# Attention layer with base feed-forward and top-two routed experts

A Trainium2 kernel in raw Bass, and a series of changes to it. Each change is traced through the code, then its result is given.

The kernel projects 16 tiles of 128 normalised tokens to queries, keys, values and gate logits, ranks eight experts per token on the vector engine, and scatters each token's row to two slots of `xd` by indirect DMA. The PE then runs 55 feed-forward tiles (16 base, 39 expert) as a software pipeline of `x_T`, `up`, `h_T` and `down`, with weights and activations split into high and low parts. The sync engine loads tiles into the two halves of `xt_in` and stores result rows, the scalar and vector engines evacuate PSUM, and Pool splits expert weights into the four slots of `ring` and refills a slot once `f_y` shows its old expert is finished. Attention over 32 units starts in the gaps of the last 16 tiles, and an output phase combines everything. Explicit semaphores with per-tile counts make the order between engines.

## The inputs

The reference program's inputs, by name, type and shape:

~~~text
L0_attn_x: float32 [2, 1024, 256]
L0_attn_W_attn: float32 [256, 576]
L0_attn_W_out: float32 [1024, 256]
L0_attn_b_out: float32 [256]
L0_ffn_gate_w: float32 [256, 8]
L0_ffn_base_gate_up: float32 [256, 1024]
L0_ffn_base_down: float32 [512, 256]
L0_ffn_expert_gate_up: float32 [8, 256, 1024]
L0_ffn_expert_down: float32 [8, 512, 256]
~~~

## The kernel

This version passes the check below. Parts that the changes do not touch are left out, as marked.

~~~python
from contextlib import ExitStack
import concourse.bass as bass
import concourse.mybir as mybir
P = 128
B, L, D = 2, 1024, 256
NH, NKV, DK, DV = 16, 4, 16, 64
E, I = 8, 512
TOK = B * L
NT = TOK // P
TB = L // P
KC = D // P
IC = I // P
NHK = NH + NKV
QK_COLS = NHK * DK
VG_COLS = NKV * DV + E
XTILES = 2 * NT + E - 1
NF = NT + XTILES
ROWS = NF * P
RING = 4
TAIL = 16
ST = 64
MCOL = 48
PAIRS = NH // 2
GROUPS = B * NKV
QH = 512
QT = QH // P
UNITS = GROUPS * 2 * (L // QH)
EPS = 1e-5
SCALE = DK ** -0.5
C_ID, C_TRI, C_COS, C_SIN = 0, 128, 256, 384
C_TIE = 512
C_THR = C_TIE + E * E
C_TIX = C_THR + NT
C_ALL = C_TIX + XTILES
def build(nc, x, w_attn, w_out, b_out, gate_w, base_gu, base_dn, exp_gu, exp_dn, consts, out):
    F32, F32R, I32 = mybir.dt.float32, mybir.dt.float32r, mybir.dt.int32
    ALU, ACT, AX = mybir.AluOpType, mybir.ActivationFunctionType, mybir.AxisListType
    ds = bass.ds
    ctx = ExitStack()
    with ctx:
        def sb(name, shape, dt=F32):
            return ctx.enter_context(nc.sbuf_tensor(name, shape, dt))
        def sb_both(name, shape):
            with nc.sbuf_tensor(name + "_r", shape, F32R) as as_r:
                pass
            return sb(name, shape), as_r
        def sem(name):
            return ctx.enter_context(nc.semaphore(name))
        xd = nc.dram_tensor("xd", (ROWS, D), F32, kind="Internal").ap()
        yd = nc.dram_tensor("yd", (ROWS, D), F32, kind="Internal").ap()
        qd = nc.dram_tensor("qd", ((GROUPS + 1) * 2 * L, P), F32, kind="Internal").ap()
        kd = nc.dram_tensor("kd", ((GROUPS // 2 + 1) * L, 2 * ST), F32, kind="Internal").ap()
        vd = nc.dram_tensor("vd", ((GROUPS // 2 + 1) * L, 2 * DV), F32, kind="Internal").ap()
        cd = nc.dram_tensor("cd", ((UNITS + 1) * P, QH), F32, kind="Internal").ap()
# ... lines 55 to 63 left out
        GU, DN = KC * 2 * I, IC * D
        WS = GU + DN
# ... lines 66 to 112 left out
        std = sb("std", [P, NT])
        rstd = sb("rstd", [P, NT])
        mpart = sb("mpart", [P, 2, QT * 2 * 2])
        lg = sb("lg", [P, NT, E])
        r_gt = sb("r_gt", [P, NT * E * E])
        r_eq = sb("r_eq", [P, NT * E * E])
        rank = sb("rank", [P, NT, E])
        sel = sb("sel", [P, 3, NT, E])
        tmp = sb("tmp", [P, NT, E])
        best = sb("best", [P, 2, NT])
        wts = sb("wts", [P, 4, NT])
        cum = sb("cum", [P, 2, 8 + NT, E])
        cumt = sb("cumt", [P, 2, 4 + E])
        ntl = sb("ntl", [P, E])
        slotf = sb("slotf", [P, NT, E])
        posf = sb("posf", [P, 2, NT])
        pos = sb("pos", [P, 2, NT], I32)
        etf = sb("etf", [P, XTILES])
        nought = sb("nought", [P, 1])
        eslot = sb("eslot", [P, XTILES], I32)
        eready = sb("eready", [P, XTILES], I32)
        efree = sb("efree", [P, E - RING], I32)
        ps_s = [ctx.enter_context(nc.psum_tensor(f"ps_s{i}", [P, 2 * 512], F32)) for i in range(2)]
        ps = [ctx.enter_context(nc.psum_tensor(f"ps{i}", [P, 512], F32)) for i in range(4, 8)]
        bank = [ps_s[0][:, 0:512], ps_s[0][:, 512:1024], ps_s[1][:, 0:512], ps_s[1][:, 512:1024]] + [p[:, :] for p in ps]
        ps_ctx, ps_misc = bank[6], bank[7]
        s_cst, s_win, s_wbase, s_bias = sem("cst_in"), sem("w_in_in"), sem("w_base_in"), sem("bias_in")
        s_wexp = [sem(f"w_expert_in{i}") for i in range(E)]
        w_free, w_hi, w_split, b_hi, b_split = sem("w_place_free"), sem("w_high_parts"), sem("w_expert_split"), sem("w_base_high"), sem("w_base_split")
        r_tab, f_xtl, f_htl = sem("r_tables_ready"), sem("f_xT_low_ready"), sem("f_hT_low_ready")
        s_x = [sem(f"x_in{i}") for i in range(4)]
        s_mem = sem("constants_set")
        s_zero = sem("scratch_zeroed")
        s_bn, s_mv, s_veps, s_std, s_rstd = sem("bn_done"), sem("mv_done"), sem("veps_done"), sem("std_done"), sem("rstd_done")
        a_xn = sem("a_xn_ready")
        a_xl = sem("a_xn_tile")
        a_xtp, a_xt = sem("a_xT_in_psum"), sem("a_xT_ready")
        a_qk, a_vg = sem("a_qk_in_psum"), sem("a_vg_in_psum")
        a_vev = sem("a_v_evacuated")
# ... lines 152 to 165 left out
        t_p1, t_red, t_negm = sem("t_pass1_in_psum"), sem("t_pass1_reduced"), sem("t_negmax_ready")
        t_s, t_e, t_pv = sem("t_scores_in_psum"), sem("t_exp_done"), sem("t_pv_done")
        t_add, t_sum, t_cev = sem("t_probs_added"), sem("t_probs_summed"), sem("t_ctx_evacuated")
        t_rd, t_nrm = sem("t_den_inverted"), sem("t_ctx_normalised")
        t_cst = [sem(f"t_ctx_stored{i}") for i in range(2)]
        t_set = sem("t_standin_set")
        o_w = sem("o_w_in")
        o_in = [sem(f"o_tile_in{i}") for i in range(2)]
        o_ct = [sem(f"o_ctx_in{i}") for i in range(4)]
        o_y = [sem(f"o_rows_picked{i}") for i in range(4)]
        o_mm, o_f, o_done = sem("o_in_psum"), sem("o_chain"), sem("o_ready")
        o_st = [sem(f"o_stored{i}") for i in range(2)]
        PRO = [(-3, "T1"), (-3, "K0"), (-3, "K1"), (-3, "K2"), (-3, "K3"), (-2, "T1"), (-1, "T1"), (-1, "T2")]
        SLOT = {"T1": 0, "K0": 1, "K2": 1, "DEN": 3, "T2": 5, "K1": 6, "K3": 6}
        BODY = []
# ... lines 181 to 183 left out
        def misc_index(it, lu, name):
            if it is None:
                return PRO.index((lu, name)) if lu < 0 else len(PRO) + 4 * len(BODY)
            return it * len(BODY) + (len(PRO) + BODY.index((lu, name)))
        def before_unit(it, lu):
            if it is None:
                return {-2: 5, -1: 6}[lu]
            if lu == 0:
                return it * len(BODY) + len(PRO)
            return misc_index(it, lu - 1, "K3" if lu % 4 == 2 else "T2") + 1
        def misc_before(it, lu, m):
            return it * len(BODY) + (len(PRO) + len([n for l, n in BODY if l < lu or (l == lu and SLOT[n] <= 2 * m)]))
        FILL_BANK = [4, 5, 7, 4, 5, 4, 7, 5]
        FILL_AGO = [3, 2, 4, 3, 3, 2, 4, 3]
        def misc_of(lu, slot):
            return [n for l, n in BODY if l == lu and SLOT[n] == slot]
        def at(it, lu, per, plus=0):
            return per * lu + plus if it is None else it * (8 * per) + (per * lu + plus)
        YS_ALL = [16 + 16 * ((NF + 1 - h) // 2) for h in range(2)]
        def base_part(q):
            third = slice(q * DN, (q + 1) * DN) if q < 2 else slice(0, DN)
            low = slice(third.start + (GU if q < 2 else DN), third.stop + (GU if q < 2 else DN))
            raw, w = (base_gu_raw, base_gu_w) if q < 2 else (base_dn_raw, base_dn_w)
            return raw[:, low], w[:, third], w[:, low]
# ... lines 208 to 216 left out
        def _(sp):
# ... lines 218 to 224 left out
            for b in range(B):
# ... lines 226 to 228 left out
                with sp.Fori(0, TB // 2) as i:
                    for h in range(2):
                        t = i * 2 + (b * TB + h)
                        row = i * (2 * P) + h * P
                        sp.wait_ge(a_vev, t + 1)
                        sp.dma_start(vb[ds(row, P), :, :], v_out[:, h, :].rearrange("p (c d) -> p c d", c=NKV // 2)).then_inc(a_qst[h], 16)
                        sp.wait_ge(a_lo, 2 * t + 2)
                        sp.dma_start(qb[ds(row, P), :, :], stack[:, h, 0:NH, :].rearrange("p (c e) k -> p c (e k)", c=PAIRS)).then_inc(a_qst[h], 16)
                        sp.dma_start(kb[ds(row, P), :, :], stack[:, h, NH:NHK, :].rearrange("p (c e) k -> p c (e k)", e=2)).then_inc(a_qst[h], 16)
            def load_base(n, h):
                sp.wait_ge(f_xtp, n - 1)
                sp.dma_start(xt_in[:, h:h + 1, :], xs[:, ds(n, 1), :]).then_inc(f_xl[h], 16)
            def load_x(n, h):
                sp.wait_ge(f_xtp, n - 1)
                sp.dma_start(xt_in[:, h, :], xd[ds(n * P, P), :]).then_inc(f_xl[h], 16)
            def store_y(n, h):
                sp.wait_ge(f_ye, n + 1)
                sp.dma_start(yd[ds(n * P, P), :], y_sb[:, h, :]).then_inc(f_ys[h], 16)
            load_base(2, 0)
            with sp.Fori(0, (NT - 4) // 2) as i:
                for h in range(2):
                    n = i * 2 + (1 + h)
                    load_base(n + 2, (1 + h) % 2)
                    store_y(n - 1, h)
            load_base(NT - 1, 1)
            store_y(NT - 4, 0)
            sp.wait_ge(s_disp, 16 * 2 * NT)
            def move_xy(steps, n0):
                with sp.Fori(0, steps // 2) as i:
                    for h in range(2):
                        n = i * 2 + (n0 + h)
                        load_x(n + 2, (n0 + h) % 2)
                        store_y(n - 1, (n0 + h + 1) % 2)
            move_xy(20, NT - 2)
            def load_q(v, r):
                sp.dma_start(q_nat[:, r, :, :], qd[ds(v * QH, QH), :].rearrange("(t p) c -> p t c", p=P)).then_inc(t_q[r], 16)
            def load_k(it, g):
                sp.dma_start(k_nat[:, :, ST:2 * ST],
                             kd[ds(it * L + g // 2 * L, L), g % 2 * ST:(g % 2 + 1) * ST].rearrange("(t p) c -> p t c", p=P)).then_inc(t_k, 16)
            def load_v(it, g):
                sp.dma_start(v_nat[:, g % 2, :, :],
                             vd[ds(it * L + g // 2 * L, L), g % 2 * DV:(g % 2 + 1) * DV].rearrange("(t p) c -> p t c", p=P)).then_inc(t_v[g % 2], 16)
            for h in range(2):
                sp.wait_ge(a_qst[h], 16 + 48 * (NT // 2))
            sp.wait_ge(s_zero, 16 * 7)
            sp.wait_ge(f_xtp, NT)
            for v in range(4):
# ... lines 276 to 287 left out
            with sp.Fori(0, UNITS // 8) as it:
                for lu in range(8):
# ... lines 290 to 297 left out
                    sp.wait_ge(t_nrm, at(it, lu, 1, 3))
                    sp.dma_start(cd[ds(at(it, lu, 1) * P, P), :], ctx_nrm[:, (lu + 1) % 2, :]).then_inc(t_cst[(lu + 1) % 2], 16)
            xo = x.rearrange("b (t p) d -> (b t) p d", p=P)
            for t in range(NT):
# ... lines 302 to 319 left out
        def _(pool):
            nc.gpsimd.memset(zero[:, :], 0.0).then_inc(s_mem, 1)
            nc.gpsimd.memset(ones[:, :], 1.0).then_inc(s_mem, 1)
            nc.gpsimd.memset(stack[:, :, :, MCOL:], 0.0).then_inc(s_mem, 1)
            pool.wait_ge(s_mem, 3)
            nc.gpsimd.memset(stack[:, :, NH:, MCOL:MCOL + 1], 1.0).then_inc(s_mem, 1)
            nc.gpsimd.memset(cum[:, :, :, :], 0.0).then_inc(s_mem, 1)
            nc.gpsimd.memset(cumt[:, :, :], 0.0).then_inc(s_mem, 1)
            nc.gpsimd.memset(nought[:, :], 0.0).then_inc(s_mem, 1)
            pool.wait_ge(s_mem, 7)
            pool.wait_ge(a_xn, 2)
            for t in range(2):
                nc.gpsimd.tensor_scalar(xt_in[:, t, :], xs[:, t, :], 1.0, 0.0, ALU.mult, ALU.add).then_inc(a_xl, 1)
            for b in range(B):
                with pool.Fori(0, TB // 2 - b) as i:
                    for h in range(2):
                        t = i * 2 + (b * TB + h)
                        pool.wait_ge(a_xtp, t + 1)
                        pool.wait_ge(a_xn, t + 3)
                        nc.gpsimd.tensor_tensor(xt_in[:, h:h + 1, :], xs[:, ds(t + 2, 1), :], zero[:, :].unsqueeze(1), ALU.add).then_inc(a_xl, 1)
                        pool.wait_ge(a_hi, 2 * t + 2)
                        nc.gpsimd.tensor_tensor(stack[:, h, 0:NH, 2 * DK:3 * DK].bitcast(F32R), roped[:, h, 0:NH, :],
# ... lines 342 to 351 left out
            for t in range(2):
                pool.wait_ge(a_xtp, NT - 1 + t)
                nc.gpsimd.tensor_scalar(xt_in[:, t, :], xs[:, t, :], 1.0, 0.0, ALU.mult, ALU.add).then_inc(a_xl, 1)
            def split(e):
                o = e % RING * 2 * WS
                hi, lo, raw = ring[:, o:o + WS], ring[:, o + WS:o + 2 * WS], big[:, o + WS:o + 2 * WS]
                pool.wait_ge(s_wexp[e], 32)
                nc.gpsimd.tensor_scalar(hi, raw, 1.0, 0.0, ALU.mult, ALU.add).then_inc(w_hi, 1)
                pool.wait_ge(w_hi, e + 1)
                nc.gpsimd.tensor_tensor(lo, raw, hi.bitcast(F32), ALU.subtract).then_inc(w_split, 1)
            for e in range(RING):
                split(e)
            pool.wait_ge(s_zero, 16 * 7)
            pool.wait_ge(r_pos, 2)
            for t in range(NT):
                for s in range(2):
                    pool.indirect_dma_start(xd, bass.IndirectOffsetOnAxis(ap=pos[:, s, t:t + 1], axis=0),
                                            xs[:, t, :], None).then_inc(s_disp, 16)
            pool.wait_ge(r_tab, 3)
            for e in range(RING, E):
                tiles = pool.value_load(efree[0:1, e - RING:e - RING + 1], min_val=NT, max_val=NF)
                pool.wait_ge(f_y, tiles)
                nc.gpsimd.tensor_tensor(nought[:, :], nought[:, :], nought[:, :], ALU.add).then_inc(w_free, 1)
                pool.wait_ge(w_free, e - RING + 1)
                o = e % RING * 2 * WS + WS
                pool.dma_start(big[:, o:o + GU].rearrange("p (k n) -> p k n", k=KC),
                               exp_gu[e].rearrange("(k p) n -> p k n", p=P)).then_inc(s_wexp[e], 16)
                pool.dma_start(big[:, o + GU:o + WS].rearrange("p (k n) -> p k n", k=IC),
                               exp_dn[e].rearrange("(k p) n -> p k n", p=P)).then_inc(s_wexp[e], 16)
                split(e)
            pool.wait_ge(s_disp, 16 * 2 * NT)
            pool.wait_ge(f_xtp, NT)
            nc.gpsimd.memset(k_nat[:, :, 0:ST], 0.0).then_inc(t_kpad, 1)
            nc.gpsimd.memset(k_nat[:, :, 2 * ST:], 0.0).then_inc(t_kpad, 1)
            nc.gpsimd.memset(v_nat[:, 1, :, :], 0.0).then_inc(t_set, 1)
            pool.wait_ge(f_y, NF)
            nc.gpsimd.memset(acc[:, 1, :, :, :], 1.0).then_inc(t_set, 1)
            pool.sem_inc(t_add, 6)
# ... lines 390 to 412 left out
                    pool.wait_ge(o_y[(t - 3) % 4], 32 * ((t - 3) // 4 + 1))
        @block.scalar
        def _(act):
            def load_expert(e):
                o = e * 2 * WS + WS
                act.dma_start(big[:, o:o + GU].rearrange("p (k n) -> p k n", k=KC),
                              exp_gu[e].rearrange("(k p) n -> p k n", p=P)).then_inc(s_wexp[e], 16)
                act.dma_start(big[:, o + GU:o + WS].rearrange("p (k n) -> p k n", k=IC),
                              exp_dn[e].rearrange("(k p) n -> p k n", p=P)).then_inc(s_wexp[e], 16)
            for h in range(2):
                act.sem_inc(a_qst[h], 16)
                act.sem_inc(f_ys[h], 16)
                act.sem_inc(t_cst[h], 16)
                act.sem_inc(o_st[h], 16)
            act.sem_inc(t_e, 2)
            act.sem_inc(t_pv, 5)
            act.sem_inc(t_nrm, 2)
            def std_of(q):
                act.wait_ge(s_veps, q + 1)
                nc.scalar.activation(std[:, 4 * q:4 * q + 4], veps[:, 4 * q:4 * q + 4], ACT.Sqrt).then_inc(s_std, 1)
# ... lines 433 to 440 left out
            def a_xT_out(t, h):
                act.wait_ge(a_xtp, t + 1)
                act.wait_ge(a_vg, t + 1)
                nc.scalar.activation(xT[:, h, :], bank[5 * h][:, 0:D], ACT.Copy).then_inc(a_xt, 1)
            def a_out(t, h, stored):
                act.wait_ge(a_vg, t + 3)
                act.wait_ge(a_qst[h], stored)
                nc.scalar.activation(v_out[:, h, :], bank[3 + h][:, 0:NKV * DV], ACT.Copy)
                nc.scalar.activation(lg[:, ds(t, 1), :], bank[3 + h][:, NKV * DV:VG_COLS].unsqueeze(1), ACT.Copy).then_inc(a_vev, 1)
                act.wait_ge(a_ro, t + 3)
                nc.scalar.activation(stack[:, h, 0:NH, 0:2 * DK].rearrange("p h (c k) -> p h c k", c=2).bitcast(F32R),
# ... lines 452 to 455 left out
            for q in range(4):
# ... lines 457 to 463 left out
                if q < 3:
                    raw, hi, _ = base_part(q)
                    act.wait_ge(s_wbase, 32)
                    nc.scalar.activation(hi, raw, ACT.Copy).then_inc(b_hi, 1)
                if q in (1, 2):
                    load_expert(q - 1)
# ... lines 470 to 472 left out
            act.dma_start(qd[GROUPS * 2 * L:, :].rearrange("(k p) d -> p k d", p=P),
                          zero[:, 0:P].unsqueeze(1).to_broadcast([P, 2 * L // P, P])).then_inc(s_zero, 16)
            act.dma_start(kd[GROUPS // 2 * L:, :].rearrange("(k p) d -> p k d", p=P),
                          zero[:, 0:2 * ST].unsqueeze(1).to_broadcast([P, L // P, 2 * ST])).then_inc(s_zero, 16)
            act.dma_start(vd[GROUPS // 2 * L:, :].rearrange("(k p) d -> p k d", p=P),
                          zero[:, 0:2 * DV].unsqueeze(1).to_broadcast([P, L // P, 2 * DV])).then_inc(s_zero, 16)
            def ev_xT(n, h):
                act.wait_ge(f_xtp, n + 1)
                nc.scalar.activation(xT_hi[:, h, :], bank[0][:, 0:D], ACT.Copy).then_inc(f_xt, 1)
            def tanh(n, h):
                act.wait_ge(f_g, n + 1)
                nc.scalar.activation(gate_t[:, h, :], bank[1 + 2 * h], ACT.Tanh, scale=0.5).then_inc(f_th, 1)
            def ev_hT(n, h):
                act.wait_ge(f_htp, n + 1)
                nc.scalar.activation(hidT_hi[:, h, :], bank[5], ACT.Copy).then_inc(f_ht, 1)
            ev_xT(0, 0)
            for h in range(2):
# ... lines 490 to 492 left out
            def act_step(n, h):
                tanh(n, h)
                ev_hT(n - 1, 1 - h)
                act.wait_ge(f_u, n)
                ev_xT(n + 1, 1 - h)
# ... lines 498 to 525 left out
            ADDS = [1, 1, 2, 2, 3, 4, 5, 6]
            def act_gap(n, gap):
                item, _ = gaps.get((n, gap), ((0, 0), None))
                if isinstance(item[1], str):
                    ev_misc(None, *item)
# ... lines 531 to 540 left out
            with act.Fori(0, UNITS // 8) as it:
                for lu in range(8):
                    for m in range(4):
# ... lines 544 to 551 left out
                        if m == 0:
                            act.wait_ge(t_pv, at(it, lu, 8, 8))
                            act.wait_ge(t_nrm, at(it, lu, 1, 1))
                            nc.scalar.activation(ctx_raw[:, (lu + 1) % 2, :], ps_ctx, ACT.Copy).then_inc(t_cev, 1)
                        for name in misc_of(lu, 2 * m + 1):
                            ev_misc(it, lu, name)
            act.wait_ge(t_pv, 8 * UNITS + 8)
            act.wait_ge(t_nrm, UNITS + 1)
            nc.scalar.activation(ctx_raw[:, 1, :], ps_ctx, ACT.Copy).then_inc(t_cev, 1)
            act.wait_ge(t_misc, len(PRO) + 4 * len(BODY) + 1)
            act.wait_ge(t_nrm, UNITS + 2)
# ... lines 563 to 570 left out
        def _(dve):
# ... lines 572 to 591 left out
            for q in range(4):
# ... lines 593 to 610 left out
                if q < 3:
                    raw, hi, lo = base_part(q)
                    dve.wait_ge(b_hi, q + 1)
                    nc.vector.tensor_tensor(lo, raw, hi.bitcast(F32), ALU.subtract).then_inc(b_split, 1)
            def gate_silu(n, h):
                dve.wait_ge(f_th, n + 1)
                V.scalar_tensor_tensor(gate_s[:, h, :], gate_t[:, h, :], 1.0, bank[1 + 2 * h], ALU.add, ALU.mult).then_inc(f_s, 1)
            def gate_up(n, h):
                dve.wait_ge(f_s, n + 1)
                dve.wait_ge(f_u, n + 1)
                V.scalar_tensor_tensor(hid[:, h, :], gate_s[:, h, :], 0.5, bank[2 + 2 * h], ALU.mult, ALU.mult).then_inc(f_h, 1)
            def low_xT(n, h):
                dve.wait_ge(f_xt, n + 1)
                V.tensor_tensor(xT_lo[:, h, :], bank[0][:, 0:D], xT_hi[:, h, :].bitcast(F32), ALU.subtract).then_inc(f_xtl, 1)
            def low_hT(n, h):
                dve.wait_ge(f_ht, n + 1)
                V.tensor_tensor(hidT_lo[:, h, :], bank[5], hidT_hi[:, h, :].bitcast(F32), ALU.subtract).then_inc(f_htl, 1)
            def ev_y(n, h):
                dve.wait_ge(f_y, n + 1)
                V.tensor_copy(y_sb[:, h, :], bank[6][:, 0:D]).then_inc(f_ye, 1)
            steps = [0]
            def link(ins):
                steps[0] += 1
                ins.then_inc(r_ch, 1)
                dve.wait_ge(r_ch, steps[0])
            dve.wait_ge(a_vev, NT)
            dve.wait_ge(s_mem, 7)
            V = nc.vector
            full = [P, NT, E, E]
            pre = bank[7][:, 0:NT * E].rearrange("p (t e) -> p t e", e=E)
            tot = bank[7][:, NT * E:2 * NT * E].rearrange("p (t e) -> p t e", e=E)
            c_end, x_end = 0, 1
            gt4 = r_gt[:, :].rearrange("p (t e f) -> p t e f", e=E, f=E)
# ... lines 644 to 646 left out
            def route_rank():
                link(V.tensor_tensor(gt4, l_f, l_e, ALU.is_gt))
                link(V.tensor_tensor(eq4, l_f, l_e, ALU.is_equal))
                link(V.tensor_tensor(eq4, eq4, tie.unsqueeze(1).to_broadcast(full), ALU.mult))
            def route_rank2():
                link(V.tensor_tensor(r_gt[:, :], r_gt[:, :], r_eq[:, :], ALU.add))
                link(V.tensor_reduce(rank[:, :, :], gt4, AX.X, ALU.add))
            def route_select():
                for s in range(2):
                    link(V.tensor_scalar(sel[:, s, :, :], rank[:, :, :], float(s), None, ALU.is_equal))
                    link(V.tensor_tensor(tmp[:, :, :], sel[:, s, :, :], lg[:, :, :], ALU.mult))
                    link(V.tensor_reduce(best[:, s, :], tmp[:, :, :], AX.X, ALU.add))
                V.tensor_tensor(sel[:, 2, :, :], sel[:, 0, :, :], sel[:, 1, :, :], ALU.add).then_inc(r_sel, 1)
                V.tensor_tensor(wts[:, 0, :], best[:, 1, :], best[:, 0, :], ALU.subtract).then_inc(r_d, 1)
            def route_weights():
                dve.wait_ge(r_e, 1)
                link(V.tensor_scalar(wts[:, 3, :], wts[:, 1, :], 1.0, None, ALU.add))
                link(V.reciprocal(wts[:, 2, :], wts[:, 3, :]))
                link(V.tensor_tensor(wts[:, 3, :], wts[:, 1, :], wts[:, 2, :], ALU.mult))
            def route_counts():
                dve.wait_ge(r_cnt, 1)
                link(V.tensor_copy(tmp[:, :, :], tot))
                link(V.tensor_copy(cum[:, 0, 8:, :], tmp[:, :, :]))
                src = 0
                for sh in (1, 2, 4, 8):
                    link(V.tensor_tensor(cum[:, 1 - src, 8:, :], cum[:, src, 8:, :], cum[:, src, 8 - sh:8 + NT - sh, :], ALU.add))
                    src = 1 - src
# ... lines 674 to 684 left out
            def route_experts():
# ... lines 686 to 691 left out
                link(V.tensor_scalar(eq, etf[:, :], float(RING), -float(RING), ALU.is_ge, ALU.mult))
                V.tensor_tensor(eslot[:, :], etf[:, :], eq, ALU.add).then_inc(r_tab, 1)
                V.tensor_scalar(eready[:, :], etf[:, :], 1.0, None, ALU.add).then_inc(r_tab, 1)
                V.tensor_scalar(efree[:, :], cumt[:, x_end, 4:4 + E - RING], float(NT), None, ALU.add).then_inc(r_tab, 1)
            def route_slots():
                link(V.tensor_tensor(ntl[:, :], cumt[:, x_end, 4:], ntl[:, :], ALU.subtract))
                link(V.tensor_scalar(ntl[:, :], ntl[:, :], float(P), float(TOK), ALU.mult, ALU.add))
                link(V.tensor_tensor(slotf[:, :, :], cum[:, c_end, 8:, :], tmp[:, :, :], ALU.subtract))
                link(V.tensor_tensor(slotf[:, :, :], slotf[:, :, :], pre, ALU.add))
                link(V.tensor_tensor(slotf[:, :, :], slotf[:, :, :], ntl[:, :].unsqueeze(1).to_broadcast([P, NT, E]), ALU.add))
            def route_positions():
                for s in range(2):
                    link(V.tensor_tensor(tmp[:, :, :], sel[:, s, :, :], slotf[:, :, :], ALU.mult))
                    link(V.tensor_reduce(posf[:, s, :], tmp[:, :, :], AX.X, ALU.add))
                    V.tensor_copy(pos[:, s, :], posf[:, s, :]).then_inc(r_pos, 1)
# ... lines 707 to 729 left out
            def reduce(it, lu, j):
                dve.wait_ge(t_p1, at(it, lu + 2, 16, j + 1))
                V.tensor_reduce(mpart[:, lu % 2, j:j + 1], ps_misc if it is None else bank[FILL_BANK[j % 8]], AX.X, ALU.max).then_inc(t_red, 1)
            def negmax(it, lu):
                dve.wait_ge(t_red, at(it, lu + 2, 16, 16))
                V.tensor_reduce(q_nat[:, (lu + 2) % 4, :, :].rearrange("p t (e c) -> p t e c", e=2)[:, :, :, MCOL].bitcast(F32R),
                                mpart[:, lu % 2, :].rearrange("p (t e k) -> p t e k", e=2, k=2),
                                AX.X, ALU.max, negate=True).then_inc(t_negm, 1)
            def invert(it, lu, c):
                if c == 0:
                    dve.wait_ge(t_miscev, misc_index(it, lu, "DEN") + 1)
                V.reciprocal(rden[:, c * P:(c + 1) * P], den[:, c * P:(c + 1) * P]).then_inc(t_rd, 1)
            def normalise(it, lu):
                dve.wait_ge(t_rd, at(it, lu, 4, 4))
                dve.wait_ge(t_cev, at(it, lu, 1, 1))
                dve.wait_ge(t_cst[(lu + 1) % 2], 16 * (lu // 2) + 16 if it is None else it * 64 + (16 * (lu // 2) + 16))
                V.tensor_tensor(ctx_nrm[:, (lu + 1) % 2, :], ctx_raw[:, (lu + 1) % 2, :], rden, ALU.mult).then_inc(t_nrm, 1)
            def total(it, lu):
                dve.wait_ge(t_add, at(it, lu, 6, 6))
                a = acc[:, (lu - 1) % 2, :, :, :]
                V.tensor_tensor(a[:, 0, :, :], a[:, 0, :, :], a[:, 1, :, :], ALU.add).then_inc(t_sum, 1)
            def dve_gap(n, gap):
                item, _ = gaps.get((n, gap), ((0, ""), None))
                if not isinstance(item[1], str):
                    reduce(None, *item)
                    if item[1] == 15:
                        negmax(None, item[0])
# ... lines 757 to 794 left out
            def olink(ins):
                f[0] += 1
                ins.then_inc(o_f, 1)
                dve.wait_ge(o_f, f[0])
            dve.wait_ge(s_bias, 16)
            for t in range(NT):
# ... lines 801 to 808 left out
                dve.wait_ge(o_st[h], 16 * (t // 2 + 1))
                V.tensor_tensor(fb[:, h, :], fa[:, h, :], bank[h][:, 0:D], ALU.add).then_inc(o_done, 1)
        @block.tensor
        def _(pe):
# ... lines 813 to 816 left out
            def a_xT_in(t, h):
                pe.wait_ge(a_xl, t + 1)
                for k in range(KC):
                    last = tr(bank[5 * h][:, k * P:(k + 1) * P], xt_in[:, h, k * P:(k + 1) * P], ident)
                last.then_inc(a_xtp, 1)
            def a_project(t, h):
                pe.wait_ge(a_xt, t + 1)
                pe.wait_ge(a_ro, t + 1)
                for k in range(KC):
                    last = mm(bank[1 + h][:, 0:QK_COLS], xT[:, h, k * P:(k + 1) * P], w_in[:, k, 0:QK_COLS],
                              start=k == 0, stop=k == KC - 1)
                last.then_inc(a_qk, 1)
                for k in range(KC):
                    last = mm(bank[3 + h][:, 0:VG_COLS], xT[:, h, k * P:(k + 1) * P], w_in[:, k, QK_COLS:],
                              start=k == 0, stop=k == KC - 1)
                last.then_inc(a_vg, 1)
            a_xT_in(0, 0)
            for b in range(B):
# ... lines 835 to 843 left out
            pe.wait_ge(a_vev, NT)
            def x_T(n, h, l):
                if l is None:
                    pe.wait_ge(a_xl, NT + n + 1)
                else:
                    pe.wait_ge(f_xl[h], l)
                if not (isinstance(n, int) and n == 0):
                    pe.wait_ge(f_xt, n)
                    pe.wait_ge(f_xtl, n)
                for k in range(KC):
                    last = tr(bank[0][:, k * P:(k + 1) * P], xt_in[:, h, k * P:(k + 1) * P], ident)
                last.then_inc(f_xtp, 1)
            BASE = None
            def up(n, h, half, e):
                pe.wait_ge(f_xt, n + 1)
                pe.wait_ge(f_xtl, n + 1)
                for k in range(KC):
                    o = k * 2 * I + half * I
                    if e is BASE:
                        hi, lo = base_gu_w[:, o:o + I], base_gu_w[:, GU + o:GU + o + I]
                    else:
                        hi, lo = ring[:, ds(e * (2 * WS) + o, I)], ring[:, ds(e * (2 * WS) + (WS + o), I)]
                    x_hi, x_lo = xT_hi[:, h, k * P:(k + 1) * P], xT_lo[:, h, k * P:(k + 1) * P]
                    for j, (a, b) in enumerate([(x_hi, hi), (x_hi, lo), (x_lo, hi)]):
                        last = mm(bank[1 + 2 * h + half], a, b,
                                  start=k == 0 and j == 0, stop=k == KC - 1 and j == 2)
                last.then_inc((f_g, f_u)[half], 1)
            def h_T(n, h):
                pe.wait_ge(f_h, n + 1)
                for k in range(IC):
                    last = tr(bank[5][:, k * P:(k + 1) * P], hid[:, h, k * P:(k + 1) * P], ident)
                last.then_inc(f_htp, 1)
            def down(n, h, e):
                pe.wait_ge(f_ht, n + 1)
                pe.wait_ge(f_htl, n + 1)
                for k in range(IC):
                    o = k * D
                    if e is BASE:
                        hi, lo = base_dn_w[:, o:o + D], base_dn_w[:, DN + o:DN + o + D]
                    else:
                        hi, lo = ring[:, ds(e * (2 * WS) + (GU + o), D)], ring[:, ds(e * (2 * WS) + (WS + GU + o), D)]
                    h_hi, h_lo = hidT_hi[:, h, k * P:(k + 1) * P], hidT_lo[:, h, k * P:(k + 1) * P]
                    for j, (a, b) in enumerate([(h_hi, hi), (h_hi, lo), (h_lo, hi)]):
                        last = mm(bank[6][:, 0:D], a, b,
                                  start=k == 0 and j == 0, stop=k == IC - 1 and j == 2)
                last.then_inc(f_y, 1)
            def step(n, h, xl, e, e_before):
                up(n, h, 0, e)
                h_T(n - 1, 1 - h)
                up(n, h, 1, e)
                x_T(n + 1, 1 - h, xl)
                if not (isinstance(n, int) and n == 1):
                    pe.wait_ge(f_ye, n - 1)
                down(n - 1, 1 - h, e_before)
            x_T(0, 0, None)
            pe.wait_ge(b_split, 3)
            up(0, 0, 0, BASE)
            up(0, 0, 1, BASE)
            x_T(1, 1, None)
            for n in range(1, 4):
                step(n, n % 2, 16 * ((n + 1) // 2), BASE, BASE)
            pe.wait_ge(r_sel, 1)
            pe.wait_ge(s_mem, 2)
            sflat = sel[:, 2, :, :].rearrange("p t e -> p (t e)")
            mm(bank[7][:, 0:NT * E], tri, sflat, start=True, stop=True)
            mm(bank[7][:, NT * E:2 * NT * E], ones[:, :], sflat, start=True, stop=True).then_inc(r_cnt, 1)
            step(4, 0, 32, BASE, BASE)
            with pe.Fori(0, (NT - 6) // 2) as i:
                for h in range(2):
                    step(i * 2 + (5 + h), 1 - h, i * 16 + 48, BASE, BASE)
            step(NT - 1, 1, 16 * (NT // 2), BASE, BASE)
            pe.wait_ge(r_tab, 3)
            def slot_of(k):
                return pe.value_load(eslot[0:1, k:k + 1] if isinstance(k, int) else eslot[0:1, ds(k, 1)],
                                     min_val=0, max_val=RING - 1)
            def experts_by(k):
                return pe.value_load(eready[0:1, k:k + 1] if isinstance(k, int) else eready[0:1, ds(k, 1)],
                                     min_val=1, max_val=E)
            e1, split_by = slot_of(0), experts_by(0)
            pe.wait_ge(w_split, split_by)
            step(NT, 0, 16 * (NT // 2), e1, BASE)
            with pe.Fori(0, (NF - TAIL - NT - 1) // 2) as i:
                for h in range(2):
                    k = i * 2 + (1 + h)
                    e0, e1, split_by = slot_of(i * 2 + h), slot_of(k), experts_by(k)
                    pe.wait_ge(w_split, split_by)
                    step(i * 2 + (NT + 1 + h), 1 - h, i * 16 + 16 * (NT // 2 + 1), e1, e0)
            def misc(it, lu, name):
                pe.wait_ge(t_miscev, misc_index(it, lu, name)) if not (it is None and (lu, name) == PRO[0]) else None
                if it is not None:
                    pe.wait_ge(t_red, at(it, lu + 2, 16, 4 * ((SLOT[name] + 1) // 2) - 1))
                if name == "T1":
                    v = lu + 3
                    cnt = v // 4 * 16 + 16 if it is None else it * 32 + (v // 4 * 16 + 16)
                    pe.wait_ge(t_q[v % 4], cnt)
                    for j in range(QT):
                        last = tr(ps_misc[:, j * P:(j + 1) * P], q_nat[:, v % 4, j, :], ident)
                elif name == "T2":
                    v = lu + 1
                    pe.wait_ge(t_negm, at(it, v, 1, 1))
                    for j in range(QT):
                        last = tr(ps_misc[:, j * P:(j + 1) * P], q_nat[:, v % 4, j, :], ident)
                elif name == "DEN":
                    pe.wait_ge(t_sum, at(it, lu, 1, 1))
                    for e in range(2):
                        last = mm(ps_misc[e * DV:(e + 1) * DV, :], ones[:, 0:DV], acc[:, (lu - 1) % 2, 0, e, :],
                                  start=True, stop=True)
                else:
                    k = int(name[1])
                    g1 = 16 if it is None else it * 32 + (lu // 4 * 16 + 32)
                    pe.wait_ge(t_k, g1)
                    var = k // 2
                    c0 = ST * (1 - var)
                    for j in range(QT):
                        last = tr(ps_misc[:, j * P:(j + 1) * P], k_nat[:, (k % 2) * QT + j, c0:c0 + P], ident)
                last.then_inc(t_misc, 1)
            def fill(it, lu, j):
                qt, e, kc = j // 4, j // 2 % 2, j % 2
                if it is not None:
                    pe.wait_ge(t_red, at(it, lu + 2, 16, j - FILL_AGO[j % 8] + 1))
                    if j % 4 == 2:
                        pe.wait_ge(t_miscev, misc_before(it, lu, j // 4))
                if j == 0:
                    pe.wait_ge(t_miscev, before_unit(it, lu))
                g2 = (lu + 2) // 4 % 2
                mm(ps_misc if it is None else bank[FILL_BANK[j % 8]], QT1[:, lu % 2, qt * P:(qt + 1) * P], KT[:, g2, e, kc * 512:(kc + 1) * 512],
                   start=True, stop=True).then_inc(t_p1, 1)
            def scores(it, lu, kt):
                pe.wait_ge(t_e, at(it, lu, 8, kt + 1))
                if kt == 0:
                    pe.wait_ge(t_miscev, before_unit(it, lu))
                g2 = lu // 4 % 2
                for e in range(2):
                    last = mm(ps_s[kt % 2][:, e * 512:(e + 1) * 512], KT[:, g2, e, kt * P:(kt + 1) * P], QT2[:, lu % 2, :],
                              start=True, stop=True)
                last.then_inc(t_s, 1)
            def weighted(it, lu, kt, start, stop):
                g2 = lu // 4 % 2
                for e in range(2):
                    last = mm(ps_ctx[e * DV:(e + 1) * DV, :], v_nat[:, g2, kt, :], probs[:, kt, e, :], start=start, stop=stop)
                last.then_inc(t_pv, 1)
            def pe_gap(n, gap):
                item, before = gaps.get((n, gap), (None, None))
                if item is None:
                    return
                if before is not None and not isinstance(before[1], str):
                    pe.wait_ge(t_red, at(None, before[0] + 2, 16, before[1] + 1))
                elif before is not None:
                    pe.wait_ge(t_miscev, misc_index(None, *before) + 1)
                if isinstance(item[1], str):
                    misc(None, *item)
                else:
                    fill(None, *item)
            pe.wait_ge(t_kpad, 2)
            for n in range(NF - TAIL, NF):
                h = n % 2
                k = n - NT
                e0, e1, split_by = slot_of(k - 1), slot_of(k), experts_by(k)
                pe.wait_ge(w_split, split_by)
                up(n, h, 0, e1)
                h_T(n - 1, 1 - h)
                pe_gap(n, 0)
                up(n, h, 1, e1)
                pe_gap(n, 1)
                if n + 1 < NF:
                    x_T(n + 1, 1 - h, 16 * ((n + 1) // 2))
                pe.wait_ge(f_ye, n - 1)
                down(n - 1, 1 - h, e0)
                pe_gap(n, 2)
            h_T(NF - 1, (NF - 1) % 2)
            pe.wait_ge(f_ye, NF - 1)
            down(NF - 1, (NF - 1) % 2, e1)
            pe.wait_ge(f_ye, NF)
            pe.wait_ge(t_set, 4)
            pe.wait_ge(t_red, 32)
            weighted(None, -1, 7, True, False)
            with pe.Fori(0, UNITS // 8) as it:
                for lu in range(8):
# ... lines 1022 to 1049 left out
            for e in range(2):
                last = mm(ps_misc[e * DV:(e + 1) * DV, :], ones[:, 0:DV], acc[:, 1, 0, e, :], start=True, stop=True)
            last.then_inc(t_misc, 1)
            pe.wait_ge(o_w, 16)
            for t in range(NT):
# ... lines 1055 to 1058 left out
                for c in range(PAIRS):
                    last = mm(bank[h][:, 0:D], ct[:, t % 4, c, :], wo[:, c, :], start=c == 0, stop=c == PAIRS - 1)
                last.then_inc(o_mm, 1)
    return nc
def make_consts():
# ... lines 1064 to 1070 left out
    def tiles(a):
        return a.reshape(TB, P, DK).transpose(1, 0, 2).reshape(P, TB * DK)
    c[:, C_COS:C_COS + TB * DK] = tiles(np.concatenate([cos, cos], 1))
    c[:, C_SIN:C_SIN + TB * DK] = tiles(np.concatenate([-sin, sin], 1))
    c[:, C_TIE:C_TIE + E * E] = (np.arange(E)[None, :] < np.arange(E)[:, None]).astype(np.float32).reshape(-1)
    c[:, C_THR:C_THR + NT] = P * np.arange(NT)
    c[:, C_TIX:C_TIX + XTILES] = np.arange(XTILES)
    return c
_INS = ["L0_attn_x", "L0_attn_W_attn", "L0_attn_W_out", "L0_attn_b_out", "L0_ffn_gate_w", "L0_ffn_base_gate_up",
        "L0_ffn_base_down", "L0_ffn_expert_gate_up", "L0_ffn_expert_down"]
def kernel(**inputs):
    import numpy as np
    import concourse.bacc as bacc
# ... lines 1084 to 1086 left out
    for name in _INS:
        a = np.ascontiguousarray(inputs[name])
        arrays[name] = a
        args.append(nc.dram_tensor(name, a.shape, mybir.dt.from_np(a.dtype), kind="ExternalInput").ap())
    arrays["consts"] = make_consts()
    args.append(nc.dram_tensor("consts", arrays["consts"].shape, mybir.dt.float32, kind="ExternalInput").ap())
    args.append(nc.dram_tensor("out", (B, L, D), mybir.dt.float32, kind="ExternalOutput").ap())
# ... lines 1094 to 1097 left out
~~~

## The check

Each version is built for the chip and then run in the instruction-level simulator with its race detector on. The run must end, and the outputs must be finite and agree with the reference within bounds. A version can fail by a data race (a PSUM bank conflict among them), a semaphore race, a deadlock, NaN or inf, wrong values, a read of memory that it has not written, or a refusal by the build. The simulator fills memory that was never written with NaN and refuses most reads of bytes that still belong to an earlier tile.

## Change 1, to the kernel above

~~~diff
--- before.py
+++ after.py
@@ -914,20 +914,15 @@
             step(NT - 1, 1, 16 * (NT // 2), BASE, BASE)
             pe.wait_ge(r_tab, 3)
             def slot_of(k):
-                return pe.value_load(eslot[0:1, k:k + 1] if isinstance(k, int) else eslot[0:1, ds(k, 1)],
-                                     min_val=0, max_val=RING - 1)
-            def experts_by(k):
-                return pe.value_load(eready[0:1, k:k + 1] if isinstance(k, int) else eready[0:1, ds(k, 1)],
-                                     min_val=1, max_val=E)
-            e1, split_by = slot_of(0), experts_by(0)
-            pe.wait_ge(w_split, split_by)
-            step(NT, 0, 16 * (NT // 2), e1, BASE)
+                return pe.value_load(eslot[0:1, k] if isinstance(k, slice) else eslot[0:1, ds(k, 1)], min_val=0, max_val=RING - 1)
+            def wait_expert(k):
+                pe.wait_ge(w_split, pe.value_load(eready[0:1, k] if isinstance(k, slice) else eready[0:1, ds(k, 1)], min_val=1, max_val=E))
+            wait_expert(slice(0, 1))
+            step(NT, 0, 16 * (NT // 2), slot_of(slice(0, 1)), BASE)
             with pe.Fori(0, (NF - TAIL - NT - 1) // 2) as i:
                 for h in range(2):
-                    k = i * 2 + (1 + h)
-                    e0, e1, split_by = slot_of(i * 2 + h), slot_of(k), experts_by(k)
-                    pe.wait_ge(w_split, split_by)
-                    step(i * 2 + (NT + 1 + h), 1 - h, i * 16 + 16 * (NT // 2 + 1), e1, e0)
+                    wait_expert(i * 2 + (1 + h))
+                    step(i * 2 + (NT + 1 + h), 1 - h, i * 16 + 16 * (NT // 2 + 1), slot_of(i * 2 + (1 + h)), slot_of(i * 2 + h))
             def misc(it, lu, name):
                 pe.wait_ge(t_miscev, misc_index(it, lu, name)) if not (it is None and (lu, name) == PRO[0]) else None
                 if it is not None:
@@ -998,8 +993,8 @@
             for n in range(NF - TAIL, NF):
                 h = n % 2
                 k = n - NT
-                e0, e1, split_by = slot_of(k - 1), slot_of(k), experts_by(k)
-                pe.wait_ge(w_split, split_by)
+                wait_expert(slice(k, k + 1))
+                e0, e1 = slot_of(slice(k - 1, k)), slot_of(slice(k, k + 1))
                 up(n, h, 0, e1)
                 h_T(n - 1, 1 - h)
                 pe_gap(n, 0)
~~~

The change drops `experts_by`, puts the `w_split` wait into a new `wait_expert`, and loads each expert slot through `slot_of` where `step` or the tail loop takes it. Two things are to be checked: whether every `up` and `down` still receives the `eslot` entry of its own tile, the last `down` included, and whether each tile's `w_split` wait still precedes its first read of `ring`.

`step(n, h, xl, e, e_before)` hands its fourth argument to `up(n, ...)` and its fifth to `down(n - 1, ...)`. Tile 16 passes `slot_of(slice(0, 1))` and `BASE`. Loop tile `i * 2 + (NT + 1 + h)` is expert tile `i * 2 + (1 + h)`; it passes that index for `up` and `i * 2 + h` for `down`, in 11 trips of two for n = 17 to 38. A slice picks one column of `eslot`, and a loop expression goes through `ds(k, 1)`, so either form reads one element. The tail, n = 39 to 54, loads k - 1 and k; `e1` of n = 54 is entry 38 and is still bound at `down(NF - 1, (NF - 1) % 2, e1)`. Every call gets its own tile's entry.

`wait_expert` stands before each expert `step` and before the first `up` of each tail tile, all behind `pe.wait_ge(r_tab, 3)`. It waits for `eready`, expert number plus 1, and `split(e)` brings `w_split` to e + 1 with its write of `lo`, after waiting for `hi`. A `down` of tile n - 1 is covered by that tile's own earlier wait, since `w_split` only rises.

Verdict: it passes the check.

Result: the version passed the check.

## Change 2, to the kernel above

~~~diff
--- before.py
+++ after.py
@@ -634,7 +634,7 @@
                 ins.then_inc(r_ch, 1)
                 dve.wait_ge(r_ch, steps[0])
             dve.wait_ge(a_vev, NT)
-            dve.wait_ge(s_mem, 7)
+            dve.wait_ge(s_mem, 6)
             V = nc.vector
             full = [P, NT, E, E]
             pre = bank[7][:, 0:NT * E].rearrange("p (t e) -> p t e", e=E)
~~~

The change lowers from 7 to 6 the `s_mem` count for which the vector engine waits before routing. Two things are to be checked: whether `s_mem` at 6 implies that the memsets of `cum` and `cumt` have finished, and whether nothing that the vector engine does after this wait depends on the memset of `nought`.

Pool raises `s_mem` seven times: `zero`, `ones` and the two `stack` memsets make 4, `cum` makes 5, `cumt` 6, `nought` 7. The Trainium skill's GPSIMD page says that an instruction completes when all eight cores are done, and its TensorE page that each core takes its queue in strict order. A core that has finished `nought` has therefore finished `cumt`, and the seventh increment cannot come in ahead of the sixth. A count of 6 means that `cum` and `cumt` are set.

`nought` is used by Pool's own `nc.gpsimd.tensor_tensor(nought[:, :], ...)`, which lies behind `pool.wait_ge(s_mem, 7)`. The vector engine is ordered behind that memset as well. The line above the edited one is `dve.wait_ge(a_vev, NT)`: `a_out` raises `a_vev` after `a_vg`, `a_project` raises `a_vg` after `a_xt`, `a_xT_out` raises `a_xt` after `a_xtp`, and `a_xT_in` raises `a_xtp` after `a_xl`. Pool's first `a_xl` increment follows its wait for 7. All seven memsets are thus complete before routing starts, and the lower count loses no order.

Verdict: it passes the check.

Result: the version passed the check.

## Change 3, to the kernel above

~~~diff
--- before.py
+++ after.py
@@ -137,7 +137,7 @@
         bank = [ps_s[0][:, 0:512], ps_s[0][:, 512:1024], ps_s[1][:, 0:512], ps_s[1][:, 512:1024]] + [p[:, :] for p in ps]
         ps_ctx, ps_misc = bank[6], bank[7]
         s_cst, s_win, s_wbase, s_bias = sem("cst_in"), sem("w_in_in"), sem("w_base_in"), sem("bias_in")
-        s_wexp = [sem(f"w_expert_in{i}") for i in range(E)]
+        s_wexp = [sem(f"w_expert_in{i}") for i in range(2)]
         w_free, w_hi, w_split, b_hi, b_split = sem("w_place_free"), sem("w_high_parts"), sem("w_expert_split"), sem("w_base_high"), sem("w_base_split")
         r_tab, f_xtl, f_htl = sem("r_tables_ready"), sem("f_xT_low_ready"), sem("f_hT_low_ready")
         s_x = [sem(f"x_in{i}") for i in range(4)]
@@ -355,7 +355,7 @@
             def split(e):
                 o = e % RING * 2 * WS
                 hi, lo, raw = ring[:, o:o + WS], ring[:, o + WS:o + 2 * WS], big[:, o + WS:o + 2 * WS]
-                pool.wait_ge(s_wexp[e], 32)
+                pool.wait_ge(s_wexp[e // RING], 32 * (e % RING + 1))
                 nc.gpsimd.tensor_scalar(hi, raw, 1.0, 0.0, ALU.mult, ALU.add).then_inc(w_hi, 1)
                 pool.wait_ge(w_hi, e + 1)
                 nc.gpsimd.tensor_tensor(lo, raw, hi.bitcast(F32), ALU.subtract).then_inc(w_split, 1)
@@ -375,9 +375,9 @@
                 pool.wait_ge(w_free, e - RING + 1)
                 o = e % RING * 2 * WS + WS
                 pool.dma_start(big[:, o:o + GU].rearrange("p (k n) -> p k n", k=KC),
-                               exp_gu[e].rearrange("(k p) n -> p k n", p=P)).then_inc(s_wexp[e], 16)
+                               exp_gu[e].rearrange("(k p) n -> p k n", p=P)).then_inc(s_wexp[1], 16)
                 pool.dma_start(big[:, o + GU:o + WS].rearrange("p (k n) -> p k n", k=IC),
-                               exp_dn[e].rearrange("(k p) n -> p k n", p=P)).then_inc(s_wexp[e], 16)
+                               exp_dn[e].rearrange("(k p) n -> p k n", p=P)).then_inc(s_wexp[1], 16)
                 split(e)
             pool.wait_ge(s_disp, 16 * 2 * NT)
             pool.wait_ge(f_xtp, NT)
@@ -416,9 +416,9 @@
             def load_expert(e):
                 o = e * 2 * WS + WS
                 act.dma_start(big[:, o:o + GU].rearrange("p (k n) -> p k n", k=KC),
-                              exp_gu[e].rearrange("(k p) n -> p k n", p=P)).then_inc(s_wexp[e], 16)
+                              exp_gu[e].rearrange("(k p) n -> p k n", p=P)).then_inc(s_wexp[0], 16)
                 act.dma_start(big[:, o + GU:o + WS].rearrange("p (k n) -> p k n", k=IC),
-                              exp_dn[e].rearrange("(k p) n -> p k n", p=P)).then_inc(s_wexp[e], 16)
+                              exp_dn[e].rearrange("(k p) n -> p k n", p=P)).then_inc(s_wexp[0], 16)
             for h in range(2):
                 act.sem_inc(a_qst[h], 16)
                 act.sem_inc(f_ys[h], 16)
@@ -927,7 +927,7 @@
                     k = i * 2 + (1 + h)
                     e0, e1, split_by = slot_of(i * 2 + h), slot_of(k), experts_by(k)
                     pe.wait_ge(w_split, split_by)
-                    step(i * 2 + (NT + 1 + h), 1 - h, i * 16 + 16 * (NT // 2 + 1), e1, e0)
+                    step(i * 2 + (NT + 1 + h), 1 - h, i * 16 + 16 * (NT // 2 + h), e1, e0)
             def misc(it, lu, name):
                 pe.wait_ge(t_miscev, misc_index(it, lu, name)) if not (it is None and (lu, name) == PRO[0]) else None
                 if it is not None:
~~~

The change replaces the eight `s_wexp` semaphores by two with cumulative counts, and puts `h` for 1 in the expert loop's `f_xl` count. Two things are to be checked: whether each count in `split` is reached only when both DMAs of expert `e` have landed in `big`, and whether the `f_xl` count covers the load of the tile that `x_T` transposes.

`load_expert(0)` and `load_expert(1)` are issued by the scalar engine in passes q = 1 and q = 2. Each starts two DMAs, and all four now raise `s_wexp[0]` by 16. The wait printed before the second call is `act.wait_ge(s_wbase, 32)`, which concerns the base weights, so the loads of both experts can be in flight together. Pool's `split(0)` waits for `s_wexp[0]` at 32. The Trainium skill's DMA page says that a transfer's engines finish independently, each adding its own share, and that two DMAs in flight on one semaphore can fill each other's count. Increments from expert 1 can therefore complete the 32 while part of expert 0 is still missing from `big`. The wait does not say whose data has landed, which is a semaphore race. On `s_wexp[1]` each refill's loads are followed by their own `split(e)`, so those counts stay distinct.

The loop's `f_xl` count is a second fault: with h = 0 it asks 128 + 16i for tile 18 + 2i, whose load completes 144 + 16i. It is met later, because the PE enters that loop only after `w_split` has reached at least 1, which needs `split(0)` to have passed its wait.

Verdict: it fails with a semaphore race.

Result: the version failed with a semaphore race.

~~~text
SemaphoreRace: Pool (I-756) waits for semaphore $104 w_expert_in0 >= 32, which can be met by Activation (I-1524) (incremented it to 16), Activation (I-1525) (incremented it to 32) and also by Activation (I-1585) (incremented it to 48), Activation (I-1586) (incremented it to 64): on hardware the wait may pass after either.
~~~

## Change 4, on top of change 1

~~~diff
--- before.py
+++ after.py
@@ -881,10 +881,10 @@
                     if e is BASE:
                         hi, lo = base_dn_w[:, o:o + D], base_dn_w[:, DN + o:DN + o + D]
                     else:
-                        hi, lo = ring[:, ds(e * (2 * WS) + (GU + o), D)], ring[:, ds(e * (2 * WS) + (WS + GU + o), D)]
+                        hi, lo = big[:, ds(e * (2 * WS) + (GU + o), D)], big[:, ds(e * (2 * WS) + (WS + GU + o), D)]
                     h_hi, h_lo = hidT_hi[:, h, k * P:(k + 1) * P], hidT_lo[:, h, k * P:(k + 1) * P]
                     for j, (a, b) in enumerate([(h_hi, hi), (h_hi, lo), (h_lo, hi)]):
-                        last = mm(bank[6][:, 0:D], a, b,
+                        last = mm(bank[6][:, 0:D], a.bitcast(F32R), b.bitcast(F32R),
                                   start=k == 0 and j == 0, stop=k == IC - 1 and j == 2)
                 last.then_inc(f_y, 1)
             def step(n, h, xl, e, e_before):
~~~

The change makes `down` slice the expert weights from `big` instead of `ring` and bitcasts both matmul operands to `F32R`. Two things are to be checked: whether the build accepts `F32R` operands taken by bitcast from `big` at a register-held offset, and whether those slices of `big` name the same bytes that `split` wrote as `hi` and `lo` through `ring`.

`split` already goes from `F32R` to `F32` by `hi.bitcast(F32)`: both types are four bytes wide, so a bitcast changes neither offset nor count. The slices keep the expressions `ds(e * (2 * WS) + (GU + o), D)` and `ds(e * (2 * WS) + (WS + GU + o), D)`, with the same register-held slot. The two matmul operands are again both `F32R`, and the form of the access is the one used on `ring`.

`sb_both` opens an `F32R` tensor named with the suffix `_r`, closes it at once, and then opens the `F32` tensor in the space just given back; `big` and `ring` are two tensors over one stretch of SBUF. The expert DMAs write raw weights through `big` at `o + WS`. Pool then writes `hi` at `o` and `lo` at `o + WS` through `ring`. `down(16)` in `step(17, ...)` is the first expert `down`, and its first product takes `hi` through `big`. Those bytes were last written through `ring` and still belong to that earlier tensor, so the simulator refuses the read of `big`. Only its ownership rule is broken: on a chip the two names address the same bytes, with the split weights in them.

Verdict: it reads memory that it has not written, or goes out of bounds.

Result: the version read memory that it had not written, or went out of bounds.

~~~text
RuntimeError: Attempt to read data for sbuf tensor big (id: 11) accessed memory that's potentially conflicting with
  - big_r (line 44, 
~~~
